# A change to a kernel

A Trainium2 kernel in raw Bass. Each change is traced through the code before it is run; then its result is given, and at the end why.

## The inputs

The reference program's inputs, by name, type and shape:

~~~text
x: float32 [32, 128, 128]
condB_deltat: float32 [32]
itok_B_0_6: int32 [32]
L0_cond_amplitudes: float32 [64]
L0_cond_frequencies: float32 [64]
L0_ffn_weight: float32 [128, 128]
L0_ffn_aux_weight1: float32 [128, 128]
L0_ffn_aux_weight2: float32 [128, 128]
L0_ffn_bias: float32 [128]
L1_cond_down_w: float32 [8, 128, 128]
L1_cond_down_b: float32 [8, 128]
L1_cond_up_w: float32 [8, 128, 128]
L1_cond_up_b: float32 [8, 128]
L1_cond_ln_g: float32 [8, 128]
L1_cond_ln_b: float32 [8, 128]
L1_ffn_Wr: float32 [8, 128]
L1_ffn_br: float32 [8]
L1_ffn_W1: float32 [8, 512, 128]
L1_ffn_b1: float32 [8, 512]
L1_ffn_W2: float32 [8, 128, 512]
L1_ffn_b2: float32 [8, 128]
~~~

## The kernel

This version passes the check below. Parts that the changes do not touch are left out, as marked.

~~~python
from contextlib import ExitStack
import concourse.bass as bass
from concourse import mybir
P = 128
BATCHES = 32
TOKENS = BATCHES * P
EXPERTS = 8
PROFILES = 8
FF = 512
CHUNKS = FF // P
GB = 4
GROUPS = BATCHES // GB
GN = GB * P
PART = 2 * GB
PITCH = TOKENS + P
# ... lines 16 to 21 stand in the diff
ID = 2 * P
NO_TOKEN = float(1 << 20)
CW = 260
# ... lines 25 to 35 left out
SP, PE, DVE = mybir.EngineType.SP, mybir.EngineType.PE, mybir.EngineType.DVE
ROUND = 1.5 * 2.0 ** 23
def adaln_moe(nc, xT, w0, bias0, waves, prof, cond, wr, br, w1, w2, b2, out):
    rows_d = nc.dram_tensor("expert_rows", (DUMMY + P, ROW), F32).ap()
    out_rows = out.rearrange("b s d -> (b s) d")
    with ExitStack() as ctx:
        def sb(name, shape, dt=F32):
            return ctx.enter_context(nc.sbuf_tensor(name, shape, dt))
        def sem(name):
            return ctx.enter_context(nc.semaphore(name))
# ... lines 46 to 57 left out
        ident = sb("ident", [P, P])
        swap = sb("swap", [P, P])
        before = sb("before", [P, P], BF16)
# ... lines 61 to 69 left out
        ang, turns, red, cosr, sin_t, cos_t, amp_t = (trig[:, i, :] for i in range(7))
        cs = sb("cs", [P, 2, BATCHES])
        rot_c = sb("rot_c", [P, 2, GB, P])
        rot = sb("rot", [P, 2, GB, P])
# ... lines 74 to 81 left out
        stats = sb("stats", [P, 2, GB, 6])
# ... lines 83 to 89 left out
        first = sb("first", [P, GB])
# ... lines 91 to 94 left out
        slot = sb("slot", [P, BATCHES], I32)
# ... lines 96 to 105 left out
        pastw = sb("pastw", [1, TILES, EXPERTS])
        tsum = sb("tsum", [1, TILES])
        esum = sb("esum", [1, TILES])
        pad_row = sb("pad_row", [1, EXPERTS], I32)
        tile_e = sb("tile_e", [1, TILES], I32)
        tile_r = sb("tile_r", [1, TILES], I32)
        rows = sb("rows", [P, 3, ROW])
        ids = sb("ids", [P, 6], I32)
        zero_i = sb("zero_i", [P, 1], I32)
        tileT = sb("tileT", [P, 3, P])
# ... lines 116 to 134 stand in the diff
        d_small = sem("d_small")
        d_x = [sem(f"d_x{g}") for g in range(GROUPS)]
        d_cond = [sem(f"d_cond{g}") for g in range(GROUPS)]
        d_experts = sem("d_experts")
        d_scatter = sem("d_scatter")
        d_late = sem("d_late")
# ... lines 141 to 147 stand in the diff
        s_wp = sem("s_wp")
        s_wpc = sem("s_wpc")
        s_chain = sem("s_chain")
        s_red = sem("s_red")
        s_amp = sem("s_amp")
        s_cs = sem("s_cs")
# ... lines 154 to 159 stand in the diff
        s_h = sem("s_h")
        s_tanh = sem("s_tanh")
        s_x1T = sem("s_x1T")
# ... lines 163 to 165 left out
        s_zc = sem("s_zc")
        s_y = sem("s_y")
        s_yc = sem("s_yc")
# ... lines 169 to 173 left out
        s_yhat = sem("s_yhat")
        s_nT = sem("s_nT")
        s_nTc = sem("s_nTc")
        s_nr = sem("s_nr")
        s_nrc = sem("s_nrc")
# ... lines 179 to 189 left out
        s_tiles = sem("s_tiles")
# ... lines 191 to 196 left out
        s_hloc = sem("s_hloc")
        s_hhic = sem("s_hhic")
        s_out = sem("s_out")
        s_res = sem("s_res")
        s_taken = sem("s_taken")
        s_resid = sem("s_resid")
        PICKS = 5
        N_CONST = 18
        N_ALL = N_CONST + 1
        block = ctx.enter_context(nc.Block(no_gpsimd_drain=True))
        def loaded(engine, table, first, high, n=3):
            at = slice(first, first + n) if isinstance(first, int) else bass.ds(first, n)
            return nc.values_load_multi_w_load_instructions(
                table[0:1, at], engines=(engine,), min_val=0, max_val=high,
# ... lines 211 to 221 stand in the diff
            sp.dma_start(prof_s[:, :], prof.rearrange("(a n) -> a n", a=1)).then_inc(d_prof, 16)
            sp.dma_start(x1T[:, 0, :], xT[:, 0:GN]).then_inc(d_x[0], 16)
            sp.dma_start(x1T[:, 1, :], xT[:, GN:2 * GN]).then_inc(d_x[1], 16)
            sp.wait_ge(d_prof, 16)
            for g in range(GROUPS):
                profiles = nc.values_load_multi_w_load_instructions(
                    prof_s[0:1, g * GB:(g + 1) * GB], engines=(SP,), min_val=0, max_val=PROFILES - 1)[1]
                for b, p in enumerate(profiles, g * GB):
# ... lines 230 to 233 left out
            sp.dma_start(w1_s[:, :, 0:EB], w1).then_inc(d_experts, 16)
            sp.dma_start(w1_s[:, :, EB:EW], b2.partition_broadcast(P)).then_inc(d_experts, 16)
            sp.dma_start(w2_s[:, :, :, :], w2).then_inc(d_experts, 16)
            def load_rows(k, r):
                sp.dma_start(rows[:, k, :], rows_d[bass.ds(r, P), :]).then_inc(d_rows[k], 16)
            sp.wait_ge(s_tiles, 1)
            starts = loaded(SP, tile_r, 0, DUMMY)
            sp.wait_ge(d_scatter, 16 * SOONER * GB)
            for t in range(3):
                load_rows(t, starts[t])
            def slot_free(tiles_done):
                sp.wait_ge(s_tT, tiles_done)
                sp.wait_ge(s_taken, tiles_done)
                sp.wait_ge(s_resid, tiles_done)
# ... lines 248 to 266 left out
            sp.wait_ge(s_tiles, 2)
            sp.wait_ge(d_late, 16 * (BATCHES - SOONER * GB))
# ... lines 269 to 272 left out
        def _(pool):
# ... lines 274 to 287 left out
            def amplitudes(part):
                at = slice(part * PART, (part + 1) * PART)
                pool.tensor_tensor(amp_t[:, at], amp_s.broadcast_to((P, PART)), delta_s[:, at], ALU.pow)\
                    .then_inc(s_amp, 1)
            def cos_part(g):
                pool.wait_ge(s_cs, 2 * (g * GB // PART + 1))
                if g >= 2:
                    pool.wait_ge(s_rot, GB * (g - 1))
                pool.tensor_tensor(rot_c[:, g % 2, :, :], ident[:, :].unsqueeze(1).broadcast_to((P, GB, P)),
                                   cs[:, 0, g * GB:(g + 1) * GB].unsqueeze(2).broadcast_to((P, GB, P)),
                                   ALU.mult).then_inc(s_rotc, 1)
# ... lines 299 to 302 left out
            def routing_constants():
                pool.affine_select(out=before[:, :], in_=before[:, :], compare_op=ALU.is_gt, fill=0.0, base=0,
                                   pattern=[[1, P]], channel_multiplier=-1).then_inc(s_const, 1)
                pool.memset(pad[:, ID:ID + 1].bitcast(I32), int(NO_TOKEN)).then_inc(s_const, 1)
                pool.iota(falling[:, :, :], pattern=[[0, GB], [-1, EXPERTS]], base=EXPERTS, channel_multiplier=0,
                          allow_small_or_imprecise_dtypes=True).then_inc(s_const, 1)
                pool.iota(area[:, :], pattern=[[PITCH, EXPERTS]], base=0, channel_multiplier=0,
                          allow_small_or_imprecise_dtypes=True).then_inc(s_const, 1)
                pool.iota(tau[:, :], pattern=[[1, TILES]], base=0, channel_multiplier=0,
                          allow_small_or_imprecise_dtypes=True).then_inc(s_const, 1)
                pool.iota(tau128[:, :], pattern=[[P, TILES]], base=0, channel_multiplier=0,
                          allow_small_or_imprecise_dtypes=True).then_inc(s_const, 1)
                pool.memset(payload[:, :, ID:ROW], 0.0).then_inc(s_const, 1)
                pool.memset(ones_8[:, :], 1.0).then_inc(s_const, 1)
                pool.memset(zero_i[:, :], 0).then_inc(s_const, 1)
                pool.wait_ge(s_const, N_CONST)
                pool.iota(payload[:, :, ID].bitcast(I32), pattern=[[P, BATCHES]], base=0, channel_multiplier=1)\
                    .then_inc(s_const, 1)
                pool.dma_start(rows_d[DUMMY:DUMMY + P, :], pad[:, :]).then_inc(d_dummy, 16)
            def add_x(g):
                pool.wait_ge(s_tanh, g + 1)
                pool.wait_ge(s_u, g + 1)
                pool.tensor_tensor(x1T[:, g, :], x1T[:, g, :], tanh_s[:, g % 2, :], ALU.add).then_inc(s_x1T, 1)
            def deviation(g):
                pool.wait_ge(s_var, g + 1)
                pool.tensor_tensor(rstd[:, g % 2, :], vareps[:, g % 2, :], neg_half[:, :], ALU.pow)\
                    .then_inc(s_rstd, 1)
            def scatter(g, batches=range(GB)):
                pool.wait_ge(s_slot, g + 1)
                pool.wait_ge(s_nrc, g + 1)
                pool.wait_ge(s_x1c, g + 1)
                pool.wait_ge(s_const, N_ALL)
                for b in (g * GB + i for i in batches):
                    pool.indirect_dma_start(
                        out=rows_d, out_offset=bass.IndirectOffsetOnAxis(ap=slot[:, b:b + 1], axis=0),
                        in_=payload[:, b, :], in_offset=None)\
                        .then_inc(d_scatter if g < SOONER else d_late, 16)
            last_token = pool.to_reg(TOKENS - 1)
            def take_ids(k, i, arrivals):
                pool.wait_ge(d_rows[k], arrivals)
                pool.tensor_tensor(ids[:, i:i + 1], rows[:, k, ID:ID + 1].bitcast(I32), zero_i[:, :], ALU.add)\
                    .then_inc(s_taken, 1)
            def store(k, i):
                pool.indirect_dma_start(
# ... lines 347 to 391 stand in the diff
            act.wait_ge(s_const, 6)
            nc.scalar.activation(warm[:, 0:1], neg_half[:, 0:1], ACT.Sin)
            act.dma_start(bias0_s[:, :], bias0.rearrange("(p a) -> p a", a=1)).then_inc(d_small, 16)
            act.dma_start(wr_s[:, :], wr).then_inc(d_small, 16)
            act.dma_start(br_s[:, :], br.partition_broadcast(P)).then_inc(d_small, 16)
            act.wait_ge(s_t1, 1)
            nc.scalar.activation(t1[:, :], ps_u[:, 0:P], ACT.Copy).then_inc(s_t1c, 1)
            act.wait_ge(s_wp, 1)
            nc.scalar.activation(wp[:, :], ps_h[:, 0:P], ACT.Copy).then_inc(s_wpc, 1)
            act.wait_ge(s_chain, 6)
# ... lines 402 to 407 stand in the diff
                    act.wait_ge(s_h, g - 1)
                nc.scalar.activation(u[:, g % 2, :], ps_u[:, :], ACT.Copy).then_inc(s_uc, 1)
            def tanh(g):
                act.wait_ge(s_h, g + 1)
                if g >= 2:
                    act.wait_ge(s_x1T, g - 1)
                nc.scalar.activation(tanh_s[:, g % 2, :], ps_h[:, :], ACT.Tanh, bias=bias0_s[:, 0:1])\
                    .then_inc(s_tanh, 1)
            def copy_x1(g):
                act.wait_ge(s_x1, g + 1)
                nc.scalar.activation(payload[:, g * GB:(g + 1) * GB, P:2 * P],
                                     ps_x1[:, :].rearrange("p (b d) -> p b d", b=GB), ACT.Copy).then_inc(s_x1c, 1)
            def relu_z(g):
                act.wait_ge(s_z, g + 1)
                if g >= 2:
                    act.wait_ge(s_y, g - 1)
                for b in range(g * GB, g * GB + GB):
                    op = nc.scalar.activation(zT[:, g % 2, cols(b)], ps_z[:, cols(b)], ACT.Relu,
                                              bias=cond_s[:, b, 2 * P:2 * P + 1])
                op.then_inc(s_zc, 1)
            def gain(g):
                act.wait_ge(s_nT, g + 1)
                if g >= 2:
                    act.wait_ge(s_log, g - 1)
                for b in range(g * GB, g * GB + GB):
                    op = nc.scalar.activation(xnT[:, g % 2, cols(b)], ps_n[:, cols(b)], ACT.Identity,
                                              scale=cond_s[:, b, 2 * P + 2:2 * P + 3],
                                              bias=cond_s[:, b, 2 * P + 3:2 * P + 4])
                op.then_inc(s_nTc, 1)
            def copy_xn(g):
                act.wait_ge(s_nr, g + 1)
                nc.scalar.activation(payload[:, g * GB:(g + 1) * GB, 0:P],
                                     ps_nr[:, :].rearrange("p (b d) -> p b d", b=GB), ACT.Copy).then_inc(s_nrc, 1)
            def copy_tile(k, tiles_done):
                act.wait_ge(s_tT, tiles_done)
                nc.scalar.activation(tileT[:, k, :], ps_t[:, k * P:(k + 1) * P], ACT.Copy).then_inc(s_tTc, 1)
            def relu_lo(k, tiles_done):
                act.wait_ge(s_hlo, tiles_done)
                for c in range(CHUNKS // 2):
                    op = nc.scalar.activation(hT[:, k, c * P:(c + 1) * P], ps_lo[:, c * P:(c + 1) * P],
# ... lines 448 to 465 stand in the diff
            relu_lo((TILES - 1) % 3, TILES)
        @block.tensor
        def _(pe):
            def keep_clock(bank_free, n):
                for _ in range(n):
                    nc.tensor.matmul(bank_free[:, 0:P], ones_b[:, :], ones_b[:, :], start=True, stop=True)
            pe.wait_ge(s_const, 6)
            keep_clock(ps_z, 24)
# ... lines 474 to 477 left out
            nc.tensor.matmul(ps_h[:, 0:P], w0_s[:, 0, :], t1[:, :], start=True, stop=True).then_inc(s_wp, 1)
            keep_clock(ps_z, 6)
            pe.wait_ge(s_wpc, 1)
            pe.wait_ge(s_const, 9)
            def mul_w(g):
# ... lines 483 to 491 left out
            def rotate(g):
                pe.wait_ge(s_uc, g + 1)
                pe.wait_ge(s_rot, GB * (g + 1))
                if g >= 1:
                    pe.wait_ge(s_tanh, g)
                for i in range(GB):
                    op = nc.tensor.matmul(ps_h[:, i * P:(i + 1) * P], u[:, g % 2, i * P:(i + 1) * P],
                                          rot[:, g % 2, i, :], start=True, stop=True)
                op.then_inc(s_h, 1)
            def turn_x1(g):
                pe.wait_ge(s_x1T, g + 1)
                if g >= 1:
                    pe.wait_ge(s_x1c, g)
                pe.wait_ge(s_uc, min(g + 2, GROUPS))
                for i in range(GB):
                    op = nc.tensor.transpose(ps_x1[:, i * P:(i + 1) * P], x1T[:, g, i * P:(i + 1) * P], ident[:, :])
                op.then_inc(s_x1, 1)
            def down(g):
                pe.wait_ge(d_cond[g], 16 * GB)
# ... lines 511 to 518 stand in the diff
                op.then_inc(s_z, 1)
            def up(g):
                pe.wait_ge(s_zc, g + 1)
                if g >= 1:
                    pe.wait_ge(s_yc, GB * g)
                for b in range(g * GB, g * GB + GB):
                    op = nc.tensor.matmul(ps_y[:, cols(b)], cond_s[:, b, P:2 * P], zT[:, g % 2, cols(b)],
                                          start=True, stop=True)
                op.then_inc(s_y, 1)
            def turn_y(g):
                pe.wait_ge(s_yc, GB * (g + 1))
                if g >= 2:
                    pe.wait_ge(s_yhat, g - 1)
                for i in range(GB):
                    op = nc.tensor.transpose(ps_yr[g % 2][:, i * P:(i + 1) * P], yT[:, g % 2, i * P:(i + 1) * P],
                                             ident[:, :])
                op.then_inc(s_yr, 1)
# ... lines 536 to 542 stand in the diff
                op.then_inc(s_nT, 1)
            def route(g):
                pe.wait_ge(s_nTc, g + 1)
                if g >= 1:
                    pe.wait_ge(s_slot, g)
                for i in range(GB):
# ... lines 549 to 557 stand in the diff
                op.then_inc(s_nr, 1)
            def prefix(g):
                pe.wait_ge(s_onehot, g + 1)
                pe.wait_ge(s_const, N_CONST)
# ... lines 562 to 574 left out
                if g in (SOONER - 1, GROUPS - 1):
                    pe.wait_ge(s_seen, g + 2)
                    op = nc.tensor.matmul(ps_cnt, ones_b[:, :], seen[:, (g + 1) % 2, :], start=True, stop=True,
                                          skip_group_check=True)
                op.then_inc(s_pre, 1)
# ... lines 580 to 585 stand in the diff
                for half, used, done in ((ps_lo, s_hloc, s_hlo), (ps_hi, s_hhic, s_hhi)):
                    if read is not None:
                        pe.wait_ge(used, read)
                    for c in range(CHUNKS // 2) if half is ps_lo else range(CHUNKS // 2, CHUNKS):
                        op = nc.tensor.matmul(half[:, c * P:(c + 1) * P], stage[:, k, c * P:(c + 1) * P],
                                              tileT[:, k, :], start=True, stop=True)
                    op.then_inc(done, 1)
            def output(k, e, tiles_ready, freed=None):
                pe.wait_ge(s_hloc, tiles_ready)
                pe.wait_ge(s_hhic, tiles_ready)
                if freed is not None:
                    pe.wait_ge(s_res, freed)
                for c in range(CHUNKS):
                    w2_e = w2_s[:, bass.ds(e, 1), c, :].rearrange("p a d -> p (a d)")
                    op = nc.tensor.matmul(ps_out[k][:, 0:P], hT[:, k, c * P:(c + 1) * P], w2_e,
# ... lines 601 to 637 stand in the diff
                        hidden((k + 1) % 3, j * 3 + (k + 2), j * 3 + (k + 1))
                        turn_tile((k + 2) % 3, j * 16 + (16 if k == 0 else 32))
# ... lines 640 to 646 stand in the diff
            hidden((TILES - 2) % 3, TILES - 1, TILES - 2)
            turn_tile((TILES - 1) % 3, 16 * (TILES // 3))
            output((TILES - 3) % 3, expert[0], TILES - 2, TILES - 5)
            hidden((TILES - 1) % 3, TILES, TILES - 1)
            output((TILES - 2) % 3, expert[1], TILES - 1, TILES - 4)
            output((TILES - 1) % 3, expert[2], TILES, TILES - 3)
        @block.vector
        def _(dve):
# ... lines 655 to 666 left out
            nc.vector.scalar_tensor_tensor(out=red, in0=turns, scalar=-TWO_PI_C, in1=ang,
                                           op0=ALU.mult, op1=ALU.add).then_inc(s_red, 1)
# ... lines 669 to 671 left out
            nc.vector.tensor_scalar(turns, red, -1.0, None, ALU.mult).then_inc(s_red, 1)
            dve.wait_ge(s_red, 3)
            nc.vector.tensor_tensor(ang, red, turns, ALU.max).then_inc(s_red, 1)
            dve.wait_ge(s_red, 4)
            nc.vector.tensor_scalar(cosr, ang, -1.0, 1.5707963267948966, ALU.mult, ALU.add).then_inc(s_chain, 1)
            dve.wait_ge(s_sin, 2)
            def tables(part):
                dve.wait_ge(s_amp, part + 1)
                for row, wave in enumerate((cos_t, sin_t)):
                    at = slice(part * PART, (part + 1) * PART)
                    nc.vector.tensor_tensor(cs[:, row, at], wave[:, at], amp_t[:, at], ALU.mult).then_inc(s_cs, 1)
            def build_rot(g, i):
# ... lines 684 to 691 stand in the diff
                b = g * GB + i
                nc.vector.scalar_tensor_tensor(out=rot[:, g % 2, i, :], in0=swap[:, :],
                                               scalar=cs[:, 1, b:b + 1], in1=rot_c[:, g % 2, i, :],
                                               op0=ALU.mult, op1=ALU.add).then_inc(s_rot, 1)
            def add_y(g, i):
# ... lines 697 to 702 left out
                nc.vector.scalar_tensor_tensor(out=yT[:, g % 2, cols(b)], in0=ps_y[:, cols(b)],
                                               scalar=cond_s[:, b, 2 * P + 1:2 * P + 2],
                                               in1=x1T[:, g, cols(b)], op0=ALU.add, op1=ALU.add).then_inc(s_yc, 1)
            def moments(g):
# ... lines 707 to 714 left out
            def add_eps(g):
                dve.wait_ge(s_mv, g + 1)
                nc.vector.tensor_scalar(vareps[:, g % 2, :], mv[:, g % 2, :, 1], EPS, None, ALU.add)\
                    .then_inc(s_var, 1)
            def normalise(g):
# ... lines 720 to 727 left out
                op.then_inc(s_yhat, 1)
            def wide(t):
                return t.unsqueeze(2).broadcast_to((P, GB, EXPERTS))
            def pick(g, part):
                if part == 0:
# ... lines 733 to 735 left out
                    nc.vector.tensor_tensor(logits[:, :, :], ps_log.rearrange("p (b e) -> p b e", b=GB),
                                            br_s[:, :].unsqueeze(1).broadcast_to((P, GB, EXPERTS)),
                                            ALU.add).then_inc(s_pick, 1)
# ... lines 739 to 754 left out
            def count(g, part):
# ... lines 756 to 763 left out
            def find_slot(g, part):
# ... lines 765 to 801 left out
            def sooner_tiles(part):
# ... lines 803 to 830 left out
                elif part == 6:
# ... lines 832 to 835 left out
                    nc.vector.tensor_tensor(tile_r[:, 0:SOON], tsum[:, 0:SOON], tau128[:, 0:SOON], ALU.add)\
                        .then_inc(s_tiles, 1)
            def later_tiles(part):
# ... lines 839 to 859 left out
                elif part == 8:
                    nc.vector.tensor_scalar(tile_r[:, SOON:TILES], tsum[:, 0:LATER], float(DUMMY), None, ALU.min)\
                        .then_inc(s_tiles, 1)
# ... lines 863 to 867 left out
            def stage_expert(k, e):
                nc.vector.tensor_scalar(stage[:, k, :], w1_s[:, bass.ds(e, 1), :].rearrange("p a f -> p (a f)"),
                                        1.0, None, ALU.mult).then_inc(s_stage, 1)
            def residual(k, arrivals, staged, freed=None):
                dve.wait_ge(d_rows[k], arrivals)
                dve.wait_ge(s_stage, staged)
                if freed is not None:
                    dve.wait_ge(s_res, freed)
                nc.vector.tensor_tensor(resid[:, k, :], rows[:, k, P:2 * P], stage[:, k, EB:EW], ALU.add)\
                    .then_inc(s_resid, 1)
            def relu_hi(k, tiles_done):
                dve.wait_ge(s_hhi, tiles_done)
                for c in range(CHUNKS // 2, CHUNKS):
# ... lines 881 to 931 stand in the diff
                between(0)
                if e is not None:
                    dve.wait_ge(s_hloc, t + 1)
                    dve.wait_ge(s_hhic, t + 1)
                    dve.wait_ge(s_resid, t + 1)
# ... lines 937 to 943 stand in the diff
            tables(0)
            dve.wait_ge(s_cs, 2)
            dve.wait_ge(s_const, 9)
            for i in range(GB):
                op = nc.vector.tensor_scalar(rot_c[:, 0, i, :], ident[:, :], cs[:, 0, i:i + 1], None, ALU.mult)
            op.then_inc(s_rotc0, 1)
            for i in range(GB):
# ... lines 951 to 998 stand in the diff
    from concourse import mybir as _mybir
    from concourse.bass_utils import run_bass_kernel_spmd as _run
    a = {k: np.asarray(v) for k, v in inputs.items()}
# ... lines 1002 to 1029 left out
~~~

## The check

Each version is built for the chip and then run in the instruction-level simulator with its race detector on. The run must end, and the outputs must be finite and agree with the reference within bounds. A version can fail by a data race, a semaphore race, a deadlock, NaN or inf, wrong values, a read of memory that it has not written, or a refusal by the build. The simulator fills memory that was never written with NaN and refuses most reads of bytes that still belong to an earlier tile.

## Change 1, to the kernel above

~~~diff
--- before.py
+++ after.py
@@ -16,6 +16,8 @@
 DUMMY = EXPERTS * PITCH
 TILES = TOKENS // P + EXPERTS - 1
 SOONER = 4
+OVERLAPPED = 5
+ACT_COS = 5
 SOON = SOONER * GB - EXPERTS + 1
 LATER = TILES - SOON
 ROW = 260
@@ -116,19 +118,19 @@
         stage = sb("stage", [P, 3, EW])
         hT = sb("hT", [P, 3, FF])
         resid = sb("resid", [P, 3, P])
-        res = sb("res", [P, 3, P])
+        res = sb("res", [P, 6, P])
         bank = [ctx.enter_context(nc.psum_tensor(f"bank{i}", [P, GN], F32)) for i in range(8)]
         ps_u, ps_h, ps_z, ps_y, ps_r = bank[0], bank[1], bank[2], bank[3], bank[7]
         ps_yr = (bank[4], bank[6])
         ps_n = bank[5]
-        ps_nr = ps_z
+        ps_nr = ps_n
         ps_x1 = ps_u
         ps_log = ps_r[:, 0:GB * EXPERTS]
         ps_pre = ps_r[:, 64:64 + GB * EXPERTS]
         ps_cnt = ps_r[:, 128:128 + EXPERTS]
-        ps_t = bank[3]
+        ps_t = bank[2]
         ps_lo, ps_hi = bank[0], bank[1]
-        ps_out = (bank[4], bank[6], bank[5])
+        ps_out = (bank[3], bank[4], bank[6])
         d_w0 = sem("d_w0")
         d_trig = sem("d_trig")
         d_prof = sem("d_prof")
@@ -141,7 +143,7 @@
         d_pads = sem("d_pads")
         d_dummy = sem("d_dummy")
         d_rows = [sem(f"d_rows{k}") for k in range(3)]
-        d_res = [sem(f"d_res{k}") for k in range(3)]
+        d_res = [sem(f"d_res{k}") for k in range(6)]
         s_const = sem("s_const")
         s_t1 = sem("s_t1")
         s_t1c = sem("s_t1c")
@@ -154,6 +156,7 @@
         s_sin = sem("s_sin")
         s_rotc0 = sem("s_rotc0")
         s_rotc = sem("s_rotc")
+        s_rotca = sem("s_rotca")
         s_rot = sem("s_rot")
         s_u = sem("s_u")
         s_uc = sem("s_uc")
@@ -211,11 +214,14 @@
                 skip_runtime_bounds_check_because="the table's values are in this range as they are made")[1]
         def cols(b):
             return slice(b % GB * P, b % GB * P + P)
-        def in_turn(lags):
-            for t in range(min(lags.values()), GROUPS + max(lags.values())):
-                for stage_name, lag in lags.items():
-                    if 0 <= t - lag < GROUPS:
-                        yield stage_name, t - lag
+        def in_turn(lags, tile_steps=()):
+            turns = [(g + lag, order, stage_name, g) for order, (stage_name, lag) in enumerate(lags.items())
+                     for g in range(GROUPS)]
+            turns += [(when, len(lags) + order, stage_name, t)
+                      for order, (stage_name, first, every, n) in enumerate(tile_steps)
+                      for t, when in ((t, first + every * t) for t in range(n))]
+            for _, _, stage_name, g in sorted(turns):
+                yield stage_name, g
         @block.sync
         def _(sp):
             sp.dma_start(waves_s[:, :], waves).then_inc(d_trig, 16)
@@ -347,45 +353,45 @@
                     out=out_rows, out_offset=bass.IndirectOffsetOnAxis(ap=ids[:, i:i + 1], axis=0),
                     in_=res[:, k, :], in_offset=None, bounds_check=last_token, oob_is_err=False)\
                     .then_inc(d_res[k], 16)
-            for stage_name, g in in_turn({"dev": 3, "cos": -2, "add": 0, "scatter": 5}):
-                if (stage_name, g) == ("scatter", GROUPS - 3):
-                    for t in range(3):
-                        take_ids(t, t, 16)
-                if stage_name == "cos" and g < 2 or stage_name == "scatter" and g > GROUPS - 3:
-                    continue
-                {"cos": cos_part, "add": add_x, "dev": deviation, "scatter": scatter}[stage_name](g)
-                if (stage_name, g) in (("add", 0), ("add", 1)):
-                    amplitudes(g + 2)
-                if (stage_name, g) == ("add", 2):
-                    routing_constants()
             def result_ready(t):
                 pool.wait_ge(s_res, t + 1)
                 pool.wait_ge(s_taken, t + 1)
-            take_ids(0, 3, 32)
-            scatter(GROUPS - 2, (0, 1))
-            result_ready(0)
-            store(0, 0)
-            scatter(GROUPS - 2, (2, 3))
-            take_ids(1, 4, 32)
-            result_ready(1)
-            store(1, 1)
-            take_ids(2, 5, 32)
-            scatter(GROUPS - 1)
-            result_ready(2)
-            store(2, 2)
-            with pool.Fori(0, (TILES - 6) // 6) as j:
+            def take_and_store(t):
+                take_ids((t + 3) % 3, (t + 3) % 6, 16 * ((t + 3) // 3 + 1))
+                result_ready(t)
+                store(t % 6, t % 6)
+            for stage_name, g in in_turn({"cos": -1.2, "add": 0.68, "dev": 1.82, "scatter0": 3.52, "scatter1": 3.96,
+                                          "scatter2": 4.13, "scatter3": 4.3},
+                                         (("take", 8.2, 0.01, 3), ("store", 9.15, 0.33, OVERLAPPED))):
+                if stage_name == "cos" and 2 <= g < ACT_COS:
+                    cos_part(g)
+                if stage_name == "add":
+                    add_x(g)
+                    if g < 2:
+                        amplitudes(g + 2)
+                    if g == 2:
+                        routing_constants()
+                if stage_name == "dev":
+                    deviation(g)
+                if stage_name.startswith("scatter"):
+                    scatter(g, (int(stage_name[-1]),))
+                if stage_name == "take":
+                    take_ids(g, g, 16)
+                if stage_name == "store":
+                    take_and_store(g)
+            for t in range(OVERLAPPED, 6):
+                take_and_store(t)
+            with pool.Fori(1, 6) as j:
                 for q in range(6):
-                    pool.wait_ge(s_res, j * 6 + (q + 4))
-                    pool.wait_ge(s_taken, j * 6 + (q + 6))
-                    take_ids(q % 3, q, j * 32 + 16 * (q // 3 + 3))
-                    store(q % 3, (q + 3) % 6)
-            for t in range(6 + (TILES - 6) // 6 * 6, TILES + 3):
-                result_ready(t - 3)
-                if t < TILES:
-                    take_ids(t % 3, t % 6, 16 * (t // 3 + 1))
-                store((t - 3) % 3, (t - 3) % 6)
-            for k in range(3):
-                pool.wait_ge(d_res[k], 16 * (TILES // 3))
+                    pool.wait_ge(s_res, j * 6 + (q + 1))
+                    pool.wait_ge(s_taken, j * 6 + (q + 1))
+                    take_ids(q % 3, (q + 3) % 6, j * 32 + 16 * (q // 3 + 2))
+                    store(q, q)
+            for t in range(36, TILES):
+                result_ready(t)
+                store(t % 6, t % 6)
+            for k in range(6):
+                pool.wait_ge(d_res[k], 16 * ((TILES - 1 - k) // 6 + 1))
         @block.scalar
         def _(act):
             act.dma_start(w0_s[:, :, :], w0).then_inc(d_w0, 16)
@@ -402,6 +408,13 @@
             nc.scalar.activation(sin_t, red, ACT.Sin).then_inc(s_sin, 1)
             nc.scalar.activation(cos_t, cosr, ACT.Sin).then_inc(s_sin, 1)
             nc.scalar.activation(warm[:, 1:2], cosr[:, 0:1], ACT.Tanh)
+            def cos_part(g):
+                act.wait_ge(s_cs, 2 * (g * GB // PART + 1))
+                act.wait_ge(s_rot, GB * (g - 1))
+                for i in range(GB):
+                    op = nc.scalar.activation(rot_c[:, g % 2, i, :], ident[:, :], ACT.Copy,
+                                              scale=cs[:, 0, g * GB + i:g * GB + i + 1])
+                op.then_inc(s_rotca, 1)
             def copy_u(g):
                 act.wait_ge(s_u, g + 1)
                 if g >= 2:
@@ -448,18 +461,28 @@
                                               ACT.Relu, bias=stage[:, k, FF + c:FF + c + 1])
                 op.then_inc(s_hloc, 1)
             act.wait_ge(d_small, 48)
-            for stage_name, g in in_turn({"u": 0, "gain": 4, "z": 1, "tanh": 0, "x1": 1, "xn": 4}):
-                if (stage_name, g) == ("xn", GROUPS - 2):
-                    copy_tile(0, 1)
-                    relu_lo(0, 1)
-                    copy_tile(1, 2)
-                if (stage_name, g) == ("xn", GROUPS - 1):
-                    relu_lo(1, 2)
-                    copy_tile(2, 3)
+            for stage_name, g in in_turn({"cos": -1.2, "u": 0.13, "tanh": 0.39, "gain": 2.4, "x1": 1.36, "xn": 2.7, "z": 0.96},
+                                         (("copy", 8.2, 0.33, OVERLAPPED + 1), ("relu", 8.51, 0.33, OVERLAPPED))):
+                if stage_name == "cos" and g >= ACT_COS:
+                    cos_part(g)
+                if stage_name == "u":
+                    copy_u(g)
+                if stage_name == "tanh":
+                    tanh(g)
+                if stage_name == "gain":
+                    gain(g)
+                if stage_name == "x1":
+                    copy_x1(g)
+                if stage_name == "xn":
+                    copy_xn(g)
                 if stage_name == "z":
                     act.wait_ge(d_cond[g], 16 * GB)
-                {"u": copy_u, "tanh": tanh, "x1": copy_x1, "z": relu_z, "gain": gain, "xn": copy_xn}[stage_name](g)
-            with act.Fori(0, TILES // 3 - 1) as j:
+                    relu_z(g)
+                if stage_name == "copy":
+                    copy_tile(g % 3, g + 1)
+                if stage_name == "relu":
+                    relu_lo(g % 3, g + 1)
+            with act.Fori(1, TILES // 3 - 1) as j:
                 for k in range(3):
                     relu_lo((k + 2) % 3, j * 3 + (k + 3))
                     copy_tile(k, j * 3 + (k + 4))
@@ -511,8 +534,6 @@
                 pe.wait_ge(s_x1T, g + 1)
                 if g >= 1:
                     pe.wait_ge(s_zc, g)
-                if g >= 4:
-                    pe.wait_ge(s_nrc, g - 3)
                 for b in range(g * GB, g * GB + GB):
                     op = nc.tensor.matmul(ps_z[:, cols(b)], cond_s[:, b, 0:P], x1T[:, g, cols(b)],
                                           start=True, stop=True)
@@ -536,7 +557,7 @@
             def turn_yhat(g):
                 pe.wait_ge(s_yhat, g + 1)
                 if g >= 1:
-                    pe.wait_ge(s_nTc, g)
+                    pe.wait_ge(s_nrc, g)
                 for i in range(GB):
                     op = nc.tensor.transpose(ps_n[:, i * P:(i + 1) * P], yhat[:, g % 2, i * P:(i + 1) * P],
                                              ident[:, :])
@@ -549,9 +570,6 @@
                     op = nc.tensor.matmul(ps_log[:, i * EXPERTS:(i + 1) * EXPERTS],
                                           xnT[:, g % 2, i * P:(i + 1) * P], wr_s[:, :], start=True, stop=True)
                 op.then_inc(s_log, 1)
-                pe.wait_ge(s_zc, min(g + 4, GROUPS))
-                if g >= 1:
-                    pe.wait_ge(s_nrc, g)
                 for i in range(GB):
                     op = nc.tensor.transpose(ps_nr[:, i * P:(i + 1) * P], xnT[:, g % 2, i * P:(i + 1) * P],
                                              ident[:, :])
@@ -580,6 +598,10 @@
             def turn_tile(k, arrivals):
                 pe.wait_ge(d_rows[k], arrivals)
                 nc.tensor.transpose(ps_t[:, k * P:(k + 1) * P], rows[:, k, 0:P], ident[:, :]).then_inc(s_tT, 1)
+            def first_tile():
+                pe.wait_ge(s_tiles, 1)
+                pe.wait_ge(s_zc, GROUPS)
+                turn_tile(0, 16)
             def hidden(k, tiles_ready, read=None):
                 pe.wait_ge(s_stage, tiles_ready)
                 pe.wait_ge(s_tTc, tiles_ready)
@@ -601,37 +623,48 @@
                                           start=(c == 0), stop=(c == CHUNKS - 1))
                 op.then_inc(s_out, 1)
             pe.wait_ge(d_small, 48)
-            idle = {("prefix", GROUPS - 4): ps_h, ("route", GROUPS - 3): ps_h, ("nT", GROUPS - 3): ps_h,
-                    ("route", GROUPS - 2): ps_h, ("nT", GROUPS - 2): ps_h, ("prefix", GROUPS - 2): ps_out[1],
-                    ("route", GROUPS - 1): ps_out[1]}
-            steps = {"u": mul_w, "up": up, "h": rotate, "prefix": prefix, "yr": turn_y, "x1": turn_x1, "z": down,
-                     "nT": turn_yhat, "route": route}
-            for stage_name, g in in_turn({"up": 2, "u": 0, "nT": 4, "z": 1, "prefix": 5, "h": 0, "x1": 1, "yr": 2,
-                                          "route": 4}):
-                if (stage_name, g) in idle:
-                    keep_clock(idle[stage_name, g], 12)
-                if (stage_name, g) == ("prefix", GROUPS - 3):
-                    pe.wait_ge(s_tiles, 1)
+            def tile_step(t):
+                if t == 0:
+                    pe.wait_ge(d_experts, 48)
                     pe.wait_ge(s_x1c, GROUPS)
-                    turn_tile(0, 16)
-                if (stage_name, g) == ("route", GROUPS - 2):
-                    expert = loaded(PE, tile_e, 0, EXPERTS - 1)
-                    pe.wait_ge(d_experts, 48)
-                    hidden(0, 1)
-                    turn_tile(1, 16)
-                if (stage_name, g) == ("route", GROUPS - 1):
-                    hidden(1, 2, 1)
-                    turn_tile(2, 16)
-                    output(0, expert[0], 1)
-                if (stage_name, g) != ("prefix", GROUPS - 1):
-                    steps[stage_name](g)
-            hidden(2, 3, 2)
-            turn_tile(0, 32)
-            output(1, expert[1], 2)
-            prefix(GROUPS - 1)
-            hidden(0, 4, 3)
-            turn_tile(1, 32)
-            output(2, expert[2], 3)
+                hidden(t % 3, t + 1, t if t else None)
+                turn_tile((t + 1) % 3, 16 * ((t + 1) // 3 + 1))
+                if t % 3 == 1:
+                    experts[:] = loaded(PE, tile_e, t - 1, EXPERTS - 1)
+                if t == 1:
+                    pe.wait_ge(s_yc, GB * GROUPS)
+                if t == 3:
+                    pe.wait_ge(s_yhat, GROUPS)
+                if t:
+                    output((t - 1) % 3, experts[(t - 1) % 3], t, t - 3 if t > 3 else None)
+            experts = [None] * 3
+            for stage_name, g in in_turn({"up": 1.14, "u": 0, "nT": 2.28, "z": 0.9, "prefix": 3.1, "h": 0.26, "x1": 1.2,
+                                          "yr": 1.55, "route": 2.56},
+                                         (("turn", 8.16, 1, 1), ("tile", 8.45, 0.33, OVERLAPPED))):
+                if stage_name == "up":
+                    up(g)
+                if stage_name == "u":
+                    mul_w(g)
+                if stage_name == "nT":
+                    turn_yhat(g)
+                if stage_name == "z":
+                    down(g)
+                if stage_name == "prefix":
+                    prefix(g)
+                if stage_name == "h":
+                    rotate(g)
+                if stage_name == "x1":
+                    turn_x1(g)
+                if stage_name == "yr":
+                    turn_y(g)
+                if stage_name == "route":
+                    route(g)
+                if stage_name == "turn":
+                    first_tile()
+                if stage_name == "tile":
+                    tile_step(g)
+            for t in range(OVERLAPPED, 7):
+                tile_step(t)
             def tiles_between(first, last):
                 with pe.Fori(first, last) as j:
                     for k in range(3):
@@ -640,7 +673,7 @@
                         if k == 0:
                             expert = loaded(PE, tile_e, j * 3, EXPERTS - 1)
                         output(k, expert[k], j * 3 + (k + 1), j * 3 + (k - 2))
-            tiles_between(1, SOON // 3)
+            tiles_between(2, SOON // 3)
             pe.wait_ge(s_experts, 1)
             tiles_between(SOON // 3, TILES // 3 - 1)
             expert = loaded(PE, tile_e, TILES - 3, EXPERTS - 1)
@@ -684,8 +717,10 @@
                 if i == 0:
                     if g == 0:
                         dve.wait_ge(s_rotc0, 1)
+                    elif g < ACT_COS:
+                        dve.wait_ge(s_rotc, g)
                     else:
-                        dve.wait_ge(s_rotc, g)
+                        dve.wait_ge(s_rotca, g - ACT_COS + 1)
                     dve.wait_ge(s_cs, 2 * (g * GB // PART + 1))
                     if g >= 2:
                         dve.wait_ge(s_h, g - 1)
@@ -881,51 +916,12 @@
                     op = nc.vector.tensor_scalar(hT[:, k, c * P:(c + 1) * P], ps_hi[:, c * P:(c + 1) * P],
                                                  stage[:, k, FF + c:FF + c + 1], 0.0, ALU.add, ALU.max)
                 op.then_inc(s_hhic, 1)
-            def front_step(t, between=lambda part: None):
-                routed, added, built, normed = t - 5, t - 2, t + 1, t - 3
-                routing, adding = 0 <= routed < GROUPS, 0 <= added < GROUPS
-                building, norming = 0 <= built < GROUPS, 0 <= normed < GROUPS
-                if norming:
-                    moments(normed)
-                if routing:
-                    if routed == 0:
-                        dve.wait_ge(s_const, N_CONST)
-                        dve.wait_ge(d_small, 48)
-                    pick(routed, 0)
-                if norming:
-                    add_eps(normed)
-                for part in range(1, 6):
-                    if routing:
-                        pick(routed, part)
-                    between(part - 1)
-                    if adding and part < 5:
-                        add_y(added, part - 1)
-                if t in (1, 2):
-                    tables(t + 1)
-                if building:
-                    build_rot(built, 0)
-                if routing:
-                    count(routed, 0)
-                between(5)
-                if building:
-                    build_rot(built, 1)
-                if routing:
-                    count(routed, 1)
-                between(6)
-                if building:
-                    build_rot(built, 2)
-                    build_rot(built, 3)
-                if routing and routed < GROUPS - 2:
-                    for part in range(3):
-                        find_slot(routed, part)
-                if norming:
-                    normalise(normed)
             def result(k, tiles_done, stored=None):
                 dve.wait_ge(s_out, tiles_done)
                 dve.wait_ge(s_resid, tiles_done)
                 if stored is not None:
                     dve.wait_ge(d_res[k], stored)
-                nc.vector.tensor_tensor(res[:, k, :], ps_out[k][:, 0:P], resid[:, k, :], ALU.add)\
+                nc.vector.tensor_tensor(res[:, k, :], ps_out[k % 3][:, 0:P], resid[:, k % 3, :], ALU.add)\
                     .then_inc(s_res, 1)
             def step(t, e, between=lambda i: None):
                 relu_hi(t % 3, t + 1)
@@ -937,7 +933,7 @@
                     stage_expert(t % 3, e)
                 between(1)
                 if t >= 1:
-                    result((t - 1) % 3, t, 16 * ((t - 1) // 3) if t > 3 else None)
+                    result((t - 1) % 6, t, 16 * ((t - 1) // 6) if t > 6 else None)
                 between(2)
                 if t + 1 < TILES:
                     residual((t + 1) % 3, 16 * ((t + 1) // 3 + 1), t + 2, t - 1 if t >= 2 else None)
@@ -951,48 +947,72 @@
                 build_rot(0, i)
             nc.vector.memset(seen[:, 0, :], 0.0).then_inc(s_seen, 1)
             tables(1)
-            for t in range(SOONER + 5):
-                front_step(t)
-            front_step(SOONER + 5, sooner_tiles)
-            dve.wait_ge(s_tiles, 1)
-            dve.wait_ge(d_experts, 48)
-            expert = loaded(DVE, tile_e, 0, EXPERTS - 1)
-            front_step(SOONER + 6, lambda part: stage_expert(part, expert[part]) if part < 3 else None)
-            expert = loaded(DVE, tile_e, 3, EXPERTS - 1)
-            residual(0, 16, 1)
-            step(0, expert[0])
-            front_step(GROUPS + 3)
-            for part in range(3):
-                find_slot(GROUPS - 2, part)
-            step(1, expert[1])
-            front_step(GROUPS + 4)
-            step(2, expert[2])
-            for part in range(3):
-                find_slot(GROUPS - 1, part)
+            expert = [None] * 6
+            lags = {"norm": 2.09, "add0": 1.28, "slot0": 3.3, "add1": 1.34, "slot1": 3.36, "add2": 1.4, "slot2": 3.42,
+                    "add3": 1.46, "stats": 1.56, "eps": 1.73, "pick0": 2.73, "rot0": -0.25, "pick1": 2.78,
+                    "rot1": -0.2, "pick2": 2.83, "rot2": -0.15, "pick3": 2.88, "rot3": -0.1, "pick4": 2.93,
+                    "pick5": 2.98, "count0": 3.03, "count1": 3.06}
+            for stage_name, g in in_turn(lags, (("soon", 6.52, 0.085, 7), ("stage", 7.7, 0.12, 3), ("resid", 8.47, 1, 1),
+                                                ("step", 8.66, 0.33, OVERLAPPED))):
+                if stage_name == "norm":
+                    normalise(g)
+                if stage_name.startswith("add"):
+                    add_y(g, int(stage_name[-1]))
+                if stage_name.startswith("slot"):
+                    find_slot(g, int(stage_name[-1]))
+                if stage_name == "stats":
+                    moments(g)
+                if stage_name == "eps":
+                    add_eps(g)
+                if stage_name == "pick0" and g == 0:
+                    dve.wait_ge(s_const, N_CONST)
+                    dve.wait_ge(d_small, 48)
+                if stage_name.startswith("pick"):
+                    pick(g, int(stage_name[-1]))
+                if stage_name == "rot0" and g in (2, 3):
+                    tables(g)
+                if stage_name.startswith("rot") and g:
+                    build_rot(g, int(stage_name[-1]))
+                if stage_name.startswith("count"):
+                    count(g, int(stage_name[-1]))
+                if stage_name == "soon":
+                    sooner_tiles(g)
+                if stage_name == "stage":
+                    if g == 0:
+                        dve.wait_ge(s_tiles, 1)
+                        dve.wait_ge(d_experts, 48)
+                        expert[:] = loaded(DVE, tile_e, 0, EXPERTS - 1, 6)
+                    stage_expert(g, expert[g])
+                if stage_name == "resid":
+                    residual(0, 16, 1)
+                if stage_name == "step":
+                    if g == 3:
+                        expert[:] = loaded(DVE, tile_e, 6, EXPERTS - 1) * 2
+                    step(g, expert[(g + 3) % 6])
             nc.vector.tensor_tensor(pad_row[:, :], ps_cnt[0:1, :], area[0:1, :], ALU.add).then_inc(s_padrow, 1)
-            for part in range(4):
+            for part in range(5):
                 later_tiles(part)
-            expert = loaded(DVE, tile_e, 6, EXPERTS - 1)
-            step(3, expert[0], lambda i: later_tiles(4 + i))
-            step(4, expert[1], lambda i: later_tiles(7 + i) if i < 2 else None)
-            step(5, expert[2], lambda i: later_tiles(9 + i) if i < 2 else None)
+            step(5, expert[2], lambda i: later_tiles(5 + i))
+            for part in range(8, 11):
+                later_tiles(part)
             dve.wait_ge(s_experts, 1)
             step(6, loaded(DVE, tile_e, 9, EXPERTS - 1)[0])
-            with dve.Fori(2, TILES // 3 - 2) as j:
-                for k in range(3):
-                    relu_hi((k + 1) % 3, j * 3 + (k + 2))
-                    if k == 0:
-                        expert = loaded(DVE, tile_e, j * 3 + 4, EXPERTS - 1)
-                    dve.wait_ge(s_hloc, j * 3 + (k + 2))
-                    dve.wait_ge(s_hhic, j * 3 + (k + 2))
-                    dve.wait_ge(s_resid, j * 3 + (k + 2))
-                    stage_expert((k + 1) % 3, expert[k])
-                    result(k, j * 3 + (k + 1), j * 16)
-                    residual((k + 2) % 3, j * 16 + (16 if k == 0 else 32), j * 3 + (k + 3), j * 3 + k)
-            last = loaded(DVE, tile_e, TILES - 3, EXPERTS - 1)[1:]
-            for t in range(TILES - 5, TILES):
-                step(t, last[t - TILES + 5] if t < TILES - 3 else None)
-            result((TILES - 1) % 3, TILES, 16 * ((TILES - 1) // 3))
+            with dve.Fori(1, 5) as j:
+                for k in range(6):
+                    relu_hi((k + 1) % 3, j * 6 + (k + 2))
+                    if k % 3 == 0:
+                        expert = loaded(DVE, tile_e, j * 6 + (k + 4), EXPERTS - 1)
+                    dve.wait_ge(s_hloc, j * 6 + (k + 2))
+                    dve.wait_ge(s_hhic, j * 6 + (k + 2))
+                    dve.wait_ge(s_resid, j * 6 + (k + 2))
+                    stage_expert((k + 1) % 3, expert[k % 3])
+                    result(k, j * 6 + (k + 1), j * 16)
+                    residual((k + 2) % 3, j * 32 + 16 * ((k + 2) // 3 + 1), j * 6 + (k + 3), j * 6 + k)
+            for t in range(31, TILES):
+                if t in (31, 34):
+                    last = loaded(DVE, tile_e, t + 3, EXPERTS - 1, min(3, TILES - t - 3))
+                step(t, last[(t - 31) % 3] if t < TILES - 3 else None)
+            result((TILES - 1) % 6, TILES, 16 * ((TILES - 1) // 6))
 def kernel(**inputs):
     import numpy as np
     import concourse.bacc as _bacc
~~~

### Trace

1. Hunks in order.
- Constants `OVERLAPPED = 5`, `ACT_COS = 5`.
- `res` grows to 6 slots. `ps_nr` moves to bank 5 with `ps_n`, `ps_t` to bank 2 with `ps_z`, `ps_out` to banks 3, 4, 6.
- `d_res` gets 6 semaphores; `s_rotca` is new.
- `in_turn` sorts by fractional time and takes tile steps.
- Pool: new order, `take_and_store`, new loop and final waits (`ids`, `res`, `s_taken`, `d_rows`).
- ACT: new `cos_part` writing `rot_c`; new order; loop from j=1.
- PE: `down` loses `s_nrc`; `turn_yhat` waits `s_nrc`; `route` loses two waits; `first_tile`, `tile_step`; `keep_clock` fillers removed; loop from 2.
- DVE: `build_rot` waits `s_rotca`; `front_step` replaced; `result` uses 6 slots; loop of 6.

2. Constants: GROUPS 8, TILES 39, SOON 9, LATER 30. `res` grows by 1.5 KiB per partition; the total cannot be formed.

3. `rot_c` writers. Pool's loop calls `cos_part` for g = 2, 3, 4. DVE waits `s_rotc >= g` for g = 1..4, so `cos_part(1)` must come from the left-out Pool lines; the old loop also skipped `g < 2`, so the count agrees. ACT handles g = 5, 6, 7, giving `s_rotca` 1, 2, 3, and DVE waits `g - 5 + 1`. ACT's write of slot g%2 waits `s_rot >= 4(g-1)`, the end of build g-2, which itself followed the previous writer of that slot. `s_cs >= 6` (g=5) and `>= 8` (g=6,7) come from `tables(2)` at 1.75 and `tables(3)` at 2.75, fed by `amplitudes` at Pool times 0.68 and 1.68. Operands are fp32 SBUF with a pointer scale, which is legal on ScalarE.

4. Bank 5. `turn_yhat(g)` waits `s_nrc >= g`, so `copy_xn(g-1)` has read it. `route(g)` waits `s_nTc >= g+1`, so `gain(g)` has read it before the `ps_nr` transposes. Times nT 2.28, gain 2.4, route 2.56, xn 2.7, next nT 3.28 are ordered. Bank 2 no longer holds `ps_nr`, so the removed waits of `down` on `s_nrc` and of `route` on `s_zc` guarded nothing left; what `route`'s `s_nrc >= g` guarded, `turn_yhat`'s wait now covers.

5. Bank 2 as `ps_t`. `first_tile` waits `s_zc >= 8` (`relu_z(7)` at 7.96). Each later `turn_tile(t+1)` follows `hidden(t)`, which waits `s_tTc >= t+1`, so the last copy out of the bank is complete.

6. Banks 0, 1 as `ps_lo`, `ps_hi`. `tile_step(0)` waits `s_x1c >= 8` (ACT 8.36). Bank 1's last reader `tanh(7)` is covered: `turn_x1(7)` at 8.2 waits `s_x1T >= 8`, and `add_x(7)` waits `s_tanh >= 8`.

7. `ps_out`. Bank 3: `output(0)` at 8.78 follows `s_yc >= 32` (`add3(7)` at 8.46). Bank 4 is `ps_yr[0]`, last used by g=6. Does `output(1)` at 9.11 race `normalise(6)` at DVE 8.09? No direct `s_yhat` wait precedes it in `tile_step(2)`, but `turn_yhat(6)` at 8.28 waited `s_yhat >= 7` on PE. Bank 6: `output(2)` in `tile_step(3)` at 9.44 waits `s_yhat >= 8` (DVE 9.09). Reuse: `output(t-1)` waits `s_res >= t-3`, the result of tile t-4. PE experts load at t = 1, 4 for tiles 0-2 and 3-5; `tile_step(6)` turns tile 7, and loop j=2 starts with `hidden` of tile 7.

8. Front cycle check. `pick` at g+2.73 follows `route` at 2.56; `prefix` 3.1 follows `count` 3.06; slot 3.3 precedes scatter 3.52 and `route(g+1)` at 3.56. `sooner_tiles` from 6.52 follows `prefix(3)` at 6.1, and the next write of `ps_cnt` is `prefix(7)` at 10.1. The bodies of `pick`, `count`, `find_slot` and the tile parts are left out. SP needs scatters of groups 0-3, finished at 7.3, before the row loads.

9. Tile steps. `load_rows` of tile t+3 needs `s_tT`, `s_taken`, `s_resid` of tile t; its loop is left out. `tile_step(2)` at 9.11 turns tile 3: `residual(0)` at 8.47 and take 0 at 8.2 precede it. `tile_step(4)` at 9.77 turns tile 5, needing `residual(2)` in `step(1)` at 8.99. ACT `copy_tile` for tile 5 at 9.85 follows it. Pool's stores at 9.15, 9.48, 9.81, 10.14, 10.47 take ids of tiles 3..7 and wait results issued in steps at 8.99..9.98 and, for tile 4, in `step(5)`.

10. Does store 4 block? Pool order near it: scatter2(6) 10.13, store 3 at 10.14, scatter3(6) 10.3, store 4 at 10.47, scatters of group 7 from 10.52. Store 4 needs rows of tile 7, below SOON, and `result(4)` in `step(5)`. That step needs `hidden(5)` after PE's loop ends at `prefix(7)`, `relu_lo` tile 5 at ACT j=1, k=0 (`s_hlo >= 6`), and `residual(5)`. None depends on group 7's scatters. Tile 9's rows are first needed by `take_and_store` logic at tile 6, after them. ACT loop continues: j=1, k=0 copies slot 0 at count 7, tile 6, following copies 0-5.

11. DVE staging. Tiles 0-2 staged at 7.7-7.94; steps 0-2 stage `expert[3..5]`; step 3 reloads tiles 6-8 doubled, so steps 3, 4, 5 use indices 0, 1, 2. `s_tiles` reaches 2 at `later_tiles(8)`, after `step(5)`, which needs rows only of tiles up to 6. Loop j=1..4 covers t = 7..30, staging tile 6j+k+4, loaded at k = 0, 3. Residual arrivals at j=1, k=0: tile 8, 48 = 16·3. At j=4, k=5: tile 31, 128+48 = 176 = 16·11. Stored wait `j*16` for tile 6j+k matches slot k. Tail: t=31 loads 34-36, t=34 loads 37-38, `last[1]` at t=35, none from 36.

12. `ids` slots. `take_ids` for tile t+3 writes slot (t+3)%6, last read by the indirect store of tile t-3. The old loop waited for the result of tile t before the take, and that result waited `d_res` of tile t-3, since `res` had 3 slots. Is the overwrite still ordered? First reuse: `take_and_store(3)` writes slot 0 for tile 6. Its only wait is `d_rows[0] >= 48`. That load follows `s_tT`, `s_taken`, `s_resid >= 4`; `residual` of tile 3 waits `s_res >= 1`. No link in this chain includes `d_res[0]`. The first wait on any `d_res` is in `step(7)`'s equivalent, `result` of tile 6.

13. Loop trips. j=1, q=0: `s_res >= 7` is the result of tile 6, which waited `d_res[0] >= 16`, store 0. The take then writes slot 3, read by store 3, tracked by `d_res[3]`, first awaited by the result of tile 9. Last trip j=5, q=5 writes slot 2 for tile 38 with store 29 confirmed, not store 32. Pool issued the store earlier on its own queue, but the Trainium skill, "DMA: Bandwidth & Descriptors", gives the completion semaphore as the ordering a kernel has for a DMA; when the offsets are consumed, the Trainium skill does not say. The printed lines leave this write-after-read unordered at the first reuse and at the last.

14. Final waits: slots 0-2 hold 7 stores (112), slots 3-5 hold 6 (96), as `16 * ((38-k)//6 + 1)` gives.

15. Weighing. Bank moves, counts and cycles close on printed lines. The `ids` overwrite in `take_and_store(3)` against store 0's offset read has no semaphore between them on any schedule, where the old three-slot `d_res` chain supplied one. The forecast is a data race there; it passes only if the offset read counts as complete at Pool issue.

Verdict before the run: it fails with a data race (chance of passing: 27 in 100).

### Result

The version failed with a data race.

~~~text
RaceCondition: Single-core race (core 0)
WRITE(ids) without proper synchronization with prior op READ(ids) that updates d_res0 to 16, but this WRITE only waited on d_res0 >= 0.
Prior Instruction I-979 :  PL DMACopy wait:S[s_taken]>=1 out=[dt.float32@out_0_set:[[128, 4096], [1, 128]]] in=[dt.float32@res_set:[[768, 128], [1, 128]], dt.int32@ids_set:[[6, 128], [1, 1]], R[Pool_val_4095_743]] queue=qPoolDynamic mode=Copy oob_is_err=False cce_op=AluOpType.bypass single_packet=False ant_dge_precooked=False  update:S[d_res0]+=16
Current Instruction I-1019 :  PL TensorTensor wait:S[d_rows0]>=48 out=[dt.int32@ids_set:[[6, 128], [1, 1]]] in=[dt.int32@rows_set+256:[[780, 128], [1, 1]], dt.int32@zero_i_set:[[1, 128], [1, 1]]] op=AluOpType.add  update:S[s_taken]++1
~~~

## Trying a fix

Step 12 found this fault: I-979 is store 0, reading `ids` slot 0 and raising `d_res0` to 16; I-1019 is tile 6's take, with only `d_rows0` >= 48. The patch waits for store t-3 before each slot reuse, in both `take_and_store` and the loop.

~~~diff
--- before.py
+++ after.py
@@ -358,4 +358,6 @@
                 pool.wait_ge(s_taken, t + 1)
             def take_and_store(t):
+                if t >= 3:
+                    pool.wait_ge(d_res[(t + 3) % 6], 16 * ((t + 3) // 6))
                 take_ids((t + 3) % 3, (t + 3) % 6, 16 * ((t + 3) // 3 + 1))
                 result_ready(t)
@@ -386,4 +388,5 @@
                     pool.wait_ge(s_res, j * 6 + (q + 1))
                     pool.wait_ge(s_taken, j * 6 + (q + 1))
+                    pool.wait_ge(d_res[(q + 3) % 6], j * 16 + 16 * ((q + 3) // 6))
                     take_ids(q % 3, (q + 3) % 6, j * 32 + 16 * (q // 3 + 2))
                     store(q, q)
~~~

Each reuse now follows the completed store of tile t-3: 16 for t=3..8, and 96 at j=5, q=5, the sixth store of slot 2. Pool issued that store earlier, so no cycle arises, and the slot's next increment follows the wait. No space is added. The main risk is a second fault hidden in the rescheduled stages or left-out lines. Chance of passing: 80 in 100.

The patched version passed the check.

The run confirms that both waits together remove the race, and that no second fault reaches this check; neither hunk ran alone, and the patched version was not run on a chip. It cures the fault with the order a reused slot needs. The six result slots stay, and each take still precedes the wait for `s_res` outside the loop. What is given up is a take that overlaps store t-3.

## Why change 1 failed

The rule comes from the message: an indirect DMA's read of its offsets counts as done only at its completion semaphore. The Trainium skill, "DMA: Bandwidth & Descriptors", likewise makes that semaphore the ordering a kernel has for a DMA. Before the change, the three-slot `res` ring supplied the order indirectly, through the `d_res` wait of `result` and the take's wait for `s_res`. With six slots the result of tile t waits only for store t-6, and outside the loop the take of tile t+3 no longer follows the `s_res` wait for tile t. Harm on a chip is unsettled (not run).

The trace in hindsight. Step 12 decided it, and the run bears it out. The doubt in step 15, whether the offset read is complete at Pool issue, is settled for the checker only. Step 13's repeat in the loop is mended by the second hunk of the patched version; its failure alone was not run. Steps 3, 8 and 9 rested partly on left-out lines (`cos_part(1)`, the routing bodies, the `load_rows` loop), as did the load chain in step 12.

To carry over. When a ring of result buffers is deepened, list the other rings that its completion wait protected indirectly, such as the offset slots of an indirect DMA. Check that each overwrite of such a slot still follows the completion semaphore of the DMA that last read it.
